# A change to a kernel

A Trainium2 kernel in raw Bass for eight cores. Each change is traced through the code before it is run; then its result is given, and at the end why.

## The inputs

From the reference program:

~~~python
kernel_name = 'mk_conv_seq_d4_conv_nchw16_3e5210'
~~~

The reference program's inputs, by name, type and shape, before any split over the cores:

~~~text
x: float32 [8, 16, 512, 512]
L0_conv_w1: float32 [16, 16, 3, 3]
L0_conv_b1: float32 [16]
L0_conv_w2: float32 [16, 16, 3, 3]
L0_conv_b2: float32 [16]
L1_conv_w1: float32 [16, 16, 3, 3]
L1_conv_b1: float32 [16]
L1_conv_w2: float32 [16, 16, 3, 3]
L1_conv_b2: float32 [16]
L2_conv_w1: float32 [16, 16, 3, 3]
L2_conv_b1: float32 [16]
L2_conv_w2: float32 [16, 16, 3, 3]
L2_conv_b2: float32 [16]
L3_conv_W1: float32 [1, 32]
L3_conv_b1: float32 [32]
L3_conv_W2: float32 [32, 16]
L3_conv_b2: float32 [16]
L3_conv_c: float32 []
L3_conv_L_multiplier: float32 []
L3_conv_init_L: float32 []
~~~

## The kernel

This version passes the check below.

~~~python
from contextlib import ExitStack
import numpy as np
import concourse.bass as bass
from concourse import mybir
ALU = mybir.AluOpType
ACT = mybir.ActivationFunctionType
F32 = mybir.dt.float32
CORES = 8
P = 128
IMAGES, CH, ROWS, COLS = 8, 16, 512, 512
Q = 32
HALF = 64
STEPS = 32
CONVS = 6
HIDDEN = 32
EPS = 1e-6
WIDTH = COLS + 2
PLANE = COLS // 2
TILES = 4
SHARED = (0, 2, 4)
TURNED = (0, 0, 1, 1, 0, 0, 1)
NEAR = (3, 3, 3, 2, 2, 3)
FAR = (5, 3, 4, 2, 5, 3)
SUMS = 3
PAIR_SUMS = 2
NEAR_SUMS = {0: 2, 2: 3, 4: 2}
LAG = 3.0
X_LAG = 1.3
def order():
    done, ended, jobs, now = [0] * CONVS, {}, [], 0.0
    while len(jobs) < CONVS * STEPS:
        best = None
        for c in range(CONVS):
            k, L = done[c], c + 1
            if k == STEPS or (c and done[c - 1] <= min(k + 1, STEPS - 1)):
                continue
            if L < CONVS and (k >= done[L] + NEAR[L] or k >= done[L] + FAR[L]):
                continue
            if L < CONVS and L % 2 == 0 and k >= done[L + 1] + FAR[L]:
                continue
            if c == 0 and k >= done[1] + FAR[0]:
                continue
            ready = ended[c - 1, min(k + 1, STEPS - 1)] + LAG if c else X_LAG * k
            if best is None or (max(ready, now), -c) < best[:2]:
                best = (max(ready, now), -c, c, k)
        start, _, c, k = best
        now = start + (0.83 if c in SHARED else 1.0) + (0.33 if c == CONVS - 1 else 0.0)
        ended[c, k] = now
        done[c] += 1
        jobs.append((c, k))
    return jobs
JOBS = order()
SHARED_TURNS = {job: n for n, job in enumerate(job for job in JOBS if job[0] in SHARED)}
WARMING = 4
REACH = 256 + 4 * (STEPS - 1) + 2
TABLE = REACH + COLS
SMALL = (("conv_bias", CONVS), ("w1", 1), ("b1", 1), ("out_bias", 1), ("scalars", 3))
LARGE = (("row_index", TILES * STEPS), ("w2", Q), ("distance", TABLE))
def parity(L, f):
    return (f + TURNED[L]) % 2
def seam(c, k, h, f):
    L, t = c + 1, parity(c + 1, f)
    if (h, f // 2) == (0, 0):
        first = 4 * k + 2 * t - 6 + L
        return first == -1 if L % 2 else first in (-2, 0)
    return L == CONVS and (h, f // 2, k, t) == (1, 1, STEPS - 1, 1)
def conv_kernel(nc, x, weights, small, large, out):
    with ExitStack() as ctx:
        def sb(name, shape, dt=F32):
            return ctx.enter_context(nc.sbuf_tensor(name, shape, dt))
        def sem(name):
            return ctx.enter_context(nc.semaphore(name))
        w_sb = [sb(f"w{c}", [P, 5 if c in SHARED else 3, 2, 2, Q]) for c in range(CONVS)]
        small_sb = sb("small_sb", [P, sum(n for _, n in SMALL)])
        large_sb = sb("large_sb", [P, sum(n for _, n in LARGE)])
        parts = {}
        for held, names in ((small_sb, SMALL), (large_sb, LARGE)):
            at = 0
            for name, n in names:
                parts[name] = held[:, at:at + n]
                at += n
        bias_sb, w1, b1, out_bias, scalars = (parts[n] for n, _ in SMALL)
        row_sb, w2, dist_sb = (parts[n] for n, _ in LARGE)
        nears = [sb(f"near{L}", [P, NEAR[L], 2, WIDTH]) for L in range(CONVS)]
        fars = [sb(f"far{L}", [P, FAR[L], 2, WIDTH]) for L in range(CONVS)]
        near_sums = {L: sb(f"near_sums{L}", [P, NEAR_SUMS[L], 2, PLANE]) for L in SHARED}
        far_sums = {L: sb(f"far_sums{L}", [P, PAIR_SUMS, 2, PLANE]) for L in SHARED}
        shared_sb = sb("shared_sb", [P, 2, 2, PLANE])
        hidden = sb("hidden", [P, TILES, COLS])
        magnitude = sb("magnitude", [P, 4])
        final_bias = sb("final_bias", [P, 1])
        kept = [None] + [nc.dram_tensor(f"kept{L}", (2, Q, 2, WIDTH), F32, kind="Internal").ap() for L in range(1, CONVS)]
        ps = ctx.enter_context(nc.psum_tensor("ps", [P, 8, COLS], F32))
        small_in, large_in = sem("small_in"), sem("large_in")
        weights_in = [sem(f"weights_in{c}") for c in range(CONVS)]
        x_near_in = [sem(f"x_near_in{i}") for i in range(NEAR[0])]
        x_far_in = [sem(f"x_far_in{i}") for i in range(FAR[0])]
        zeros_made, padded = sem("zeros_made"), sem("padded")
        prep_v, prep_a = sem("prep_v"), sem("prep_a")
        final_bias_made = sem("final_bias_made")
        hidden_made, hidden_read = sem("hidden_made"), sem("hidden_read")
        conv_done = [sem(f"conv_done{c}") for c in range(CONVS)]
        near_made = [None] + [sem(f"near_made{L}") for L in range(1, CONVS + 1)]
        far_made = [None] + [sem(f"far_made{L}") for L in range(1, CONVS)]
        next_in = [None] + [[sem(f"next_in{L}_{i}") for i in range(FAR[L])] for L in range(1, CONVS)]
        weights_made = {c: sem(f"weights_made{c}") for c in SHARED}
        near_sums_made = {c: sem(f"near_sums_made{c}") for c in SHARED}
        far_sums_made = {c: sem(f"far_sums_made{c}") for c in SHARED}
        shared_done, shared_read = sem("shared_done"), sem("shared_read")
        added = {c: sem(f"added{c}") for c in SHARED}
        kept_in = [None] + [sem(f"kept_in{L}") for L in range(1, CONVS)]
        out_stored = [sem(f"out_stored{i}") for i in range(FAR[4])]
        block = ctx.enter_context(nc.Block())
        def half(h):
            return slice(HALF * h, HALF * (h + 1))
        def quad(q):
            return slice(Q * q, Q * (q + 1))
        def near(L, k):
            return nears[L][:, k % NEAR[L], :, :]
        def far(L, k):
            return fars[L][:, k % FAR[L], :, :]
        def sums(j):
            at = 2 * (j % SUMS)
            return ps[:, at:at + 2, :]
        def next_done(L, k):
            return next_in[L][k % FAR[L]], 32 * (k // FAR[L] + 1)
        shared = ps[:, 2 * SUMS:2 * SUMS + 2, 0:PLANE]
        def by_parity(L, slot):
            if L in SHARED:
                return slot.rearrange("p s (o n) -> p s o n", o=2)[:, :, :, 0:PLANE]
            return slot[:, :, 1:COLS + 1].rearrange("p s (n o) -> p s o n", o=2)
        def sums_by_parity(j, c):
            if c in SHARED:
                return sums(j).rearrange("p s (o n) -> p s o n", o=2)
            return sums(j).rearrange("p s (n o) -> p s o n", o=2)
        @block.sync
        def _(sp):
            def hand_on(L, k):
                sp.wait_ge(far_made[L], k + 1)
                if k < STEPS - 1:
                    sp.wait_ge(near_made[L], k + 2)
                else:
                    sp.wait_ge(kept_in[L], 48 if L % 2 else 64)
                for i, q in enumerate((quad(TURNED[L]), quad(2 + TURNED[L]))):
                    src = near(L, k + 1)[q, :, :] if k < STEPS - 1 else kept[L][i]
                    sp.dma_start(far(L, k)[q, :, :], src).then_inc(next_in[L][k % FAR[L]], 16)
            def keep(L):
                src, dst = near(L, 0), kept[L]
                low, high = quad(TURNED[L]), quad(2 + TURNED[L])
                sp.wait_ge(near_made[L], 1)
                if L % 2 == 0:
                    for i, (q, other) in enumerate(((low, high), (high, low))):
                        sp.dma_start(dst[i, :, 0, :], src[q, 1, :]).then_inc(kept_in[L], 16)
                        sp.dma_start(dst[i, :, 1, :], src[other, 0, :]).then_inc(kept_in[L], 16)
                else:
                    sp.dma_start(dst[0], src[high, :, :]).then_inc(kept_in[L], 16)
                    sp.dma_start(dst[1, :, 0, :], src[low, 1, :]).then_inc(kept_in[L], 16)
                    sp.dma_start(dst[1, :, 1, :], src[low, 0, :]).then_inc(kept_in[L], 16)
            for k in range(3):
                sp.dma_start(near(0, k), x[k, 0]).then_inc(x_near_in[k], 16)
                sp.dma_start(far(0, k), x[k, 1]).then_inc(x_far_in[k], 16)
            sp.dma_start(w_sb[1][:, 0:3, :, :, :], weights[:, 1]).then_inc(weights_in[1], 16)
            sp.wait_ge(padded, 1)
            for c, k in JOBS:
                L = c + 1
                if L < CONVS and k == 0:
                    keep(L)
                if L < CONVS and k > 0:
                    hand_on(L, k - 1)
                if L < CONVS and k == STEPS - 1:
                    hand_on(L, k)
        @block.tensor
        def _(pe):
            def position(k, to):
                pe.wait_ge(hidden_made, k + 1)
                for f in range(TILES):
                    for h in range(2):
                        mm = pe.matmul(to[quad(f), h, :], w2[half(h), :], hidden[half(h), f, :],
                                       start=True, stop=False)
                mm.then_inc(hidden_read, 1)
            def wait_near(c, k):
                if c == 0:
                    pe.wait_ge(x_near_in[k % NEAR[0]], 16 * (k // NEAR[0] + 1))
                else:
                    pe.wait_ge(near_made[c], k + 1)
            def wait_far(c, k):
                if c == 0:
                    pe.wait_ge(x_far_in[k % FAR[0]], 16 * (k // FAR[0] + 1))
                else:
                    pe.wait_ge(*next_done(c, k))
            def wait_banks(j, c, k):
                if j >= SUMS:
                    before, at = JOBS[j - SUMS]
                    if before in SHARED:
                        pe.wait_ge(added[before], at + 1)
                    else:
                        pe.wait_ge(near_made[before + 1], at + 1)
                        if before % 2 == 0:
                            pe.wait_ge(far_made[before + 1], at + 1)
                if c in SHARED and SHARED_TURNS[c, k] > 0:
                    pe.wait_ge(shared_read, SHARED_TURNS[c, k])
            def columns(c):
                if c not in SHARED:
                    return [(i, i, 0, COLS, i == 0, i == 2) for i in range(3)]
                return [(0, PLANE, 0, PLANE, True, False), (3, PLANE + 1, 0, PLANE, False, True), None,
                        (4, 0, PLANE, PLANE, True, False), (2, 1, PLANE, PLANE, False, True)]
            def conv(j, c, k):
                to, L = sums(j), c + 1
                if k == 0:
                    pe.wait_ge(weights_in[c], 16)
                    if c in SHARED:
                        pe.wait_ge(weights_made[c], 1)
                wait_banks(j, c, k)
                if L == CONVS:
                    position(k, to)
                for n, step in enumerate(columns(c)):
                    for t in range(2):
                        if n == 0:
                            (wait_far if t else wait_near)(c, k)
                        if step is None:
                            pe.wait_ge(far_sums_made[c] if t else near_sums_made[c], k + 1)
                            src = far_sums[c][:, k % PAIR_SUMS, :, :] if t else near_sums[c][:, k % NEAR_SUMS[c], :, :]
                            i, first, at, count, start, stop = 1, 0, 0, PLANE, True, True
                        else:
                            src = far(c, k) if t else near(c, k)
                            i, first, at, count, start, stop = step
                        for f in range(TILES):
                            if parity(L, f) != t:
                                continue
                            for h in range(2):
                                end = 1 if seam(c, k, h, f) else 0
                                tile = shared[quad(f), h, :] if step is None else to[quad(f), h, at:at + count]
                                mm = pe.matmul(tile, w_sb[c][half(h), i, t, end, :],
                                               src[half(h), f // 2, first:first + count],
                                               start=start and L < CONVS, stop=stop)
                    if step is None:
                        mm.then_inc(shared_done, 1)
                mm.then_inc(conv_done[c], 1)
            pe.wait_ge(zeros_made, 1)
            for _ in range(WARMING):
                for f in range(TILES):
                    for h in range(2):
                        pe.matmul(ps[quad(f), 6 + h, :], hidden[half(h), 0, 0:Q], hidden[half(h), 0, :], start=True, stop=True)
            pe.wait_ge(padded, 1)
            for j, (c, k) in enumerate(JOBS):
                conv(j, c, k)
        @block.gpsimd
        def _(pool):
            def pair_sums(src, to):
                both = by_parity(0, src)
                return nc.gpsimd.tensor_tensor(to, both[:, :, 0, :], both[:, :, 1, :], ALU.add)
            def input_sums(k):
                if k >= NEAR_SUMS[0]:
                    pool.wait_ge(conv_done[0], k - NEAR_SUMS[0] + 1)
                pool.wait_ge(x_near_in[k % NEAR[0]], 16 * (k // NEAR[0] + 1))
                pair_sums(near(0, k), near_sums[0][:, k % NEAR_SUMS[0], :, :]).then_inc(near_sums_made[0], 1)
                pool.wait_ge(x_far_in[k % FAR[0]], 16 * (k // FAR[0] + 1))
                pair_sums(far(0, k), far_sums[0][:, k % PAIR_SUMS, :, :]).then_inc(far_sums_made[0], 1)
            def complete_sums(L, k):
                pool.wait_ge(*next_done(L, k))
                if k >= PAIR_SUMS:
                    pool.wait_ge(conv_done[L], k - PAIR_SUMS + 1)
                pair_sums(far(L, k), far_sums[L][:, k % PAIR_SUMS, :, :]).then_inc(far_sums_made[L], 1)
            for L in range(CONVS):
                at = slice(PLANE, WIDTH, PLANE + 1) if L in SHARED else slice(0, WIDTH, WIDTH - 1)
                if L > 0:
                    nc.gpsimd.memset(nears[L][:, :, :, at], 0.0)
                    last = nc.gpsimd.memset(fars[L][:, :, :, at], 0.0)
            last.then_inc(padded, 1)
            if 0 in SHARED:
                input_sums(0)
            for c, k in JOBS:
                L = c + 1
                if c == 0 and 0 in SHARED and k + 1 < STEPS:
                    input_sums(k + 1)
                if L in SHARED and k > 0:
                    complete_sums(L, k - 1)
                if L in SHARED and k == STEPS - 1:
                    complete_sums(L, k)
        @block.scalar
        def _(act):
            def prepare():
                act.wait_ge(prep_v, 5)
                nc.scalar.activation(dist_sb, dist_sb, ACT.Ln, bias=1.0).then_inc(prep_a, 1)
                nc.scalar.activation(row_sb, row_sb, ACT.Ln, bias=1.0).then_inc(prep_a, 1)
            def hidden_rows(k):
                if k == 0:
                    act.wait_ge(prep_v, 8)
                    act.wait_ge(prep_a, 2)
                else:
                    act.wait_ge(hidden_read, k)
                for f in range(TILES):
                    row = 256 * (f // 2) + 4 * k + 2 * parity(CONVS, f)
                    width = COLS if k == 0 else min(COLS, row + P + 2)
                    at, which = REACH - row, f * STEPS + k
                    made = nc.scalar.activation(hidden[:, f, 0:width], dist_sb[:, at:at + width], ACT.Relu,
                                                bias=b1, scale=row_sb[:, which:which + 1])
                made.then_inc(hidden_made, 1)
            def read_shared(c, k):
                n = SHARED_TURNS[c, k]
                act.wait_ge(shared_done, n + 1)
                if n >= 2:
                    before, at = list(SHARED_TURNS)[n - 2]
                    act.wait_ge(added[before], at + 1)
                nc.scalar.activation(shared_sb[:, n % 2, :, :], shared, ACT.Identity,
                                     bias=bias_sb[:, c:c + 1]).then_inc(shared_read, 1)
            def relu_level(j, c, k):
                L = c + 1
                to = near(L, k)[:, :, 1:COLS + 1]
                if c in SHARED:
                    read_shared(c, k)
                    act.wait_ge(added[c], k + 1)
                    nc.scalar.activation(to, to, ACT.Relu).then_inc(near_made[L], 1)
                    act.wait_ge(near_made[L], k + 1)
                else:
                    act.wait_ge(conv_done[c], k + 1)
                    if k >= NEAR[L]:
                        act.wait_ge(conv_done[L], k - NEAR[L] + 1)
                    if k == NEAR[L]:
                        act.wait_ge(kept_in[L], 48)
                    nc.scalar.activation(to, sums(j), ACT.Relu, bias=bias_sb[:, c:c + 1]).then_inc(near_made[L], 1)
                if k >= FAR[L]:
                    act.wait_ge(conv_done[L], k - FAR[L] + 1)
                if c in SHARED:
                    nc.scalar.activation(far(L, k)[:, :, 1:COLS + 1], to, ACT.Copy).then_inc(far_made[L], 1)
                else:
                    nc.scalar.activation(far(L, k)[:, :, 1:COLS + 1], sums(j), ACT.Relu,
                                         bias=bias_sb[:, c:c + 1]).then_inc(far_made[L], 1)
            def transfers(c, k):
                if c == 0 and k + NEAR[0] < STEPS:
                    act.wait_ge(conv_done[0], k + 1)
                    if 0 in SHARED:
                        act.wait_ge(near_sums_made[0], k + 1)
                    load_near(k + NEAR[0])
                if c == 0 and k < 2:
                    load_far(k + 3)
                    load_weights(k + 2)
                if c == 1 and k + FAR[0] < STEPS:
                    act.wait_ge(conv_done[0], k + 1)
                    act.wait_ge(near_made[2], k + 1)
                    if 0 in SHARED:
                        act.wait_ge(far_sums_made[0], k + 1)
                    load_far(k + FAR[0])
                if c == 1 and k == 1:
                    act.dma_start(large_sb[:, :], large).then_inc(large_in, 16)
                if c == 1 and 2 <= k < 4:
                    load_weights(k + 2)
                if c == 5:
                    act.wait_ge(near_made[6], k + 1)
                    act.dma_start(out[k], far(4, k)).then_inc(out_stored[k % FAR[4]], 16)
            def load_near(k):
                act.dma_start(near(0, k), x[k, 0]).then_inc(x_near_in[k % NEAR[0]], 16)
            def load_far(k):
                act.dma_start(far(0, k), x[k, 1]).then_inc(x_far_in[k % FAR[0]], 16)
            def load_weights(c):
                act.dma_start(w_sb[c][:, 0:3, :, :, :], weights[:, c]).then_inc(weights_in[c], 16)
            act.dma_start(w_sb[0][:, 0:3, :, :, :], weights[:, 0]).then_inc(weights_in[0], 16)
            act.dma_start(small_sb[:, :], small).then_inc(small_in, 16)
            act.wait_ge(zeros_made, 1)
            nc.scalar.activation(magnitude[:, 3:4], hidden[:, 0, 0:1], ACT.Ln, bias=1.0)
            act.wait_ge(small_in, 16)
            act.wait_ge(padded, 1)
            issued = 0
            for j, (c, k) in enumerate(JOBS):
                if c % 2 == 0:
                    relu_level(j, c, k)
                    for turn in JOBS[issued:j + 1]:
                        transfers(*turn)
                    issued = j + 1
                if c == 2 and k == 0:
                    prepare()
                if c == 4 and k == 0:
                    hidden_rows(0)
                if c == 5 and k + 1 < STEPS:
                    hidden_rows(k + 1)
            for turn in JOBS[issued:]:
                transfers(*turn)
            for i in range(FAR[4]):
                act.wait_ge(out_stored[i], 16 * ((STEPS - 1 - i) // FAR[4] + 1))
        @block.vector
        def _(dve):
            def prepare():
                dve.wait_ge(large_in, 16)
                product, abs_c, threshold = magnitude[:, 0:1], magnitude[:, 1:2], magnitude[:, 2:3]
                nc.vector.tensor_tensor(product, scalars[:, 1:2], scalars[:, 2:3], ALU.mult).then_inc(prep_v, 1)
                nc.vector.scalar_tensor_tensor(out=abs_c, in0=scalars[:, 0:1], scalar=-1.0, in1=scalars[:, 0:1],
                                               op0=ALU.mult, op1=ALU.max).then_inc(prep_v, 1)
                dve.wait_ge(prep_v, 2)
                nc.vector.scalar_tensor_tensor(out=threshold, in0=product, scalar=-1.0, in1=product,
                                               op0=ALU.mult, op1=ALU.max).then_inc(prep_v, 1)
                nc.vector.tensor_scalar(dist_sb, dist_sb, abs_c, None, ALU.mult).then_inc(prep_v, 1)
                dve.wait_ge(prep_v, 3)
                nc.vector.tensor_scalar(row_sb, row_sb, threshold, abs_c, ALU.max, ALU.mult).then_inc(prep_v, 1)
            def prepare_rows():
                dve.wait_ge(prep_a, 2)
                nc.vector.tensor_scalar(row_sb, row_sb, EPS, None, ALU.add).then_inc(prep_v, 1)
                dve.wait_ge(prep_v, 6)
                nc.vector.reciprocal(row_sb, row_sb).then_inc(prep_v, 1)
                dve.wait_ge(prep_v, 7)
                nc.vector.tensor_scalar(row_sb, row_sb, w1, None, ALU.mult).then_inc(prep_v, 1)
            def weight_sums(c):
                dve.wait_ge(weights_in[c], 16)
                a_b_c = w_sb[c].rearrange("p i t e n -> p i (t e n)")
                nc.vector.tensor_tensor(a_b_c[:, 3, :], a_b_c[:, 2, :], a_b_c[:, 1, :], ALU.subtract)
                nc.vector.tensor_tensor(a_b_c[:, 4, :], a_b_c[:, 0, :], a_b_c[:, 1, :],
                                        ALU.subtract).then_inc(weights_made[c], 1)
            def add_shared(j, c, k):
                L = c + 1
                dve.wait_ge(conv_done[c], k + 1)
                if k >= NEAR[L]:
                    dve.wait_ge(conv_done[L], k - NEAR[L] + 1)
                if k == NEAR[L]:
                    dve.wait_ge(kept_in[L], 48)
                dve.wait_ge(shared_read, SHARED_TURNS[c, k] + 1)
                both = shared_sb[:, SHARED_TURNS[c, k] % 2, :, :].unsqueeze(2).broadcast_to((P, 2, 2, PLANE))
                nc.vector.tensor_tensor(by_parity(L, near(L, k)), sums_by_parity(j, c), both,
                                        ALU.add).then_inc(added[c], 1)
            def residual_level(j, c, k):
                L = c + 1
                dve.wait_ge(conv_done[c], k + 1)
                if L == 2:
                    dve.wait_ge(x_far_in[k % FAR[0]], 16 * (k // FAR[0] + 1))
                else:
                    dve.wait_ge(*next_done(L - 2, k))
                if L < CONVS:
                    if k >= NEAR[L]:
                        dve.wait_ge(conv_done[L], k - NEAR[L] + 1)
                        dve.wait_ge(far_made[L], k - NEAR[L] + 1)
                    if k == NEAR[L]:
                        dve.wait_ge(kept_in[L], 64)
                else:
                    dve.wait_ge(conv_done[4], k + 1)
                old = by_parity(L - 2, far(L - 2, k))
                to = old if L == CONVS else by_parity(L, near(L, k))
                bias = final_bias[:, 0:1] if L == CONVS else bias_sb[:, c:c + 1]
                for strip in range(2):
                    part = nc.vector.scalar_tensor_tensor(
                        out=to[:, strip, :, :], in0=sums_by_parity(j, c)[:, strip, :, :], scalar=bias,
                        in1=old[:, strip, :, :], op0=ALU.add, op1=ALU.add)
                part.then_inc(near_made[L], 1)
                if L < CONVS:
                    if k >= FAR[L]:
                        dve.wait_ge(conv_done[L], k - FAR[L] + 1)
                        dve.wait_ge(near_made[L + 2], k - FAR[L] + 1)
                        if L == 4:
                            dve.wait_ge(out_stored[k % FAR[4]], 16 * (k // FAR[4]))
                    dve.wait_ge(near_made[L], k + 1)
                    nc.vector.tensor_copy(out=far(L, k)[:, :, 0:WIDTH - 1],
                                          in_=near(L, k)[:, :, 0:WIDTH - 1]).then_inc(far_made[L], 1)
                    if L in SHARED:
                        if k >= NEAR_SUMS[L]:
                            dve.wait_ge(conv_done[L], k - NEAR_SUMS[L] + 1)
                        both = by_parity(L, near(L, k))
                        nc.vector.tensor_tensor(near_sums[L][:, k % NEAR_SUMS[L], :, :], both[:, :, 0, :],
                                                both[:, :, 1, :], ALU.add).then_inc(near_sums_made[L], 1)
            nc.vector.memset(hidden[:, 0, :], 0.0).then_inc(zeros_made, 1)
            if 0 in SHARED:
                weight_sums(0)
            dve.wait_ge(small_in, 16)
            nc.vector.tensor_tensor(final_bias[:, :], bias_sb[:, 5:6], out_bias, ALU.add).then_inc(final_bias_made, 1)
            dve.wait_ge(padded, 1)
            dve.wait_ge(final_bias_made, 1)
            for j, (c, k) in enumerate(JOBS):
                if c % 2:
                    residual_level(j, c, k)
                elif c in SHARED:
                    add_shared(j, c, k)
                if c == 2 and k == 0:
                    prepare()
                if c == 3 and k == 0:
                    prepare_rows()
                if k == 0 and c + 1 in SHARED:
                    weight_sums(c + 1)
def tiles_of(w, c):
    w = np.transpose(w, (2, 3, 1, 0))
    L = c + 1
    pairs = np.zeros((2, 2, CH, 2, 2, 3, 2, CH), w.dtype)
    for shift in range(3):
        for pair, row_in, row_out, dy in ((0, 0, 0, 0), (0, 1, 0, 1), (0, 1, 1, 0),
                                          (1, 0, 0, 2), (1, 0, 1, 1), (1, 1, 1, 2)):
            pairs[pair, row_in, :, :, :, shift, row_out, :] = w[dy, shift][:, None, None, :]
    if L % 2:
        pairs[0, 1, :, :, 1, :, 1, :] = 0
        pairs[1, 0, :, :, 1, :, 0, :] = 0
    else:
        begins = (3 - L // 2) % 2
        pairs[0, 0, :, begins, 1, :, 0, :] = 0
        pairs[1, 1, :, 1 - begins, 1, :, 1, :] = 0
    quads = np.empty_like(pairs)
    for t in range(2):
        for pair in range(2):
            quads[(t + pair + TURNED[c]) % 2, :, :, t] = pairs[pair, :, :, t]
    return np.tile(quads.reshape(HALF, 2, 2, 3, Q).transpose(0, 3, 1, 2, 4), (2, 1, 1, 1, 1))
def kernel(**inputs):
    import concourse.bacc as bacc
    from concourse.bass_utils import run_bass_kernel_spmd
    a = {k: np.asarray(v) for k, v in inputs.items()}
    f32 = np.float32
    def placed(L):
        return np.arange(COLS) % 2 * (PLANE + 1) + np.arange(COLS) // 2 if L in SHARED else np.arange(COLS) + 1
    def tiled(v):
        def pairs(first):
            return np.roll(v, -first, 1).reshape(CH, 2, 2, STEPS, 2, 2, COLS).transpose(3, 1, 4, 5, 0, 2, 6)
        near = pairs(-6)
        far = np.array(near)
        far[:, :, 0] = pairs(-2)[:, :, 0]
        tiles = np.zeros((STEPS, 2, P, 2, WIDTH), v.dtype)
        for i, level in enumerate((near, far)):
            tiles[:, i, :, :, placed(0)] = level.reshape(STEPS, P, 2, COLS).transpose(3, 0, 1, 2)
        return tiles
    convs = [(a[f"L{n}_conv_w{i}"], a[f"L{n}_conv_b{i}"]) for n in range(3) for i in (1, 2)]
    w2 = np.zeros((2, 2, HIDDEN, 2, CH), f32)
    for e in range(2):
        w2[:, e, :, e, :] = a["L3_conv_W2"]
    group = P * np.arange(2)[:, None] + np.arange(2)
    distance = np.maximum(REACH + group.reshape(4, 1) - np.arange(TABLE), 0)
    f, k = np.arange(TILES)[:, None], np.arange(STEPS)
    rows = (256 * (f // 2) + 4 * k + 2 * parity(CONVS, f)).reshape(1, -1) + group.reshape(4, 1)
    constants = {
        "conv_bias": np.stack([np.tile(b, 8) for _, b in convs], 1),
        "w1": np.tile(a["L3_conv_W1"].reshape(HIDDEN), 4),
        "b1": np.tile(a["L3_conv_b1"], 4),
        "out_bias": np.tile(a["L3_conv_b2"], 8),
        "scalars": np.tile(np.stack([a["L3_conv_c"], a["L3_conv_L_multiplier"], a["L3_conv_init_L"]]), P),
        "row_index": np.repeat(rows.astype(f32), Q, 0),
        "w2": w2,
        "distance": np.repeat(distance.astype(f32), Q, 0),
    }
    shared = {
        "weights": np.stack([tiles_of(w, c) for c, (w, _) in enumerate(convs)], 1),
        "small": np.concatenate([constants[n].reshape(P, -1) for n, _ in SMALL], 1),
        "large": np.concatenate([constants[n].reshape(P, -1) for n, _ in LARGE], 1),
    }
    shared = {name: np.ascontiguousarray(v) for name, v in shared.items()}
    in_maps = [{"x": tiled(a["x"][n]), **shared} for n in range(CORES)]
    nc = bacc.Bacc("TRN2", target_bir_lowering=False, num_devices=1)
    aps = {name: nc.dram_tensor(name, v.shape, mybir.dt.from_np(v.dtype), kind="ExternalInput").ap()
           for name, v in in_maps[0].items()}
    out = nc.dram_tensor("out", (STEPS, P, 2, WIDTH), F32, kind="ExternalOutput").ap()
    conv_kernel(nc, out=out, **aps)
    results = run_bass_kernel_spmd(nc, in_maps, core_ids=list(range(CORES))).results
    images = [np.asarray(r["out"])[:, :, :, placed(4)].reshape(STEPS, 2, 2, 2, CH, 2, COLS)[:, :, ::-1 if TURNED[CONVS] else 1]
              .transpose(4, 1, 5, 0, 2, 3, 6).reshape(CH, ROWS, COLS) for r in results]
    return np.stack(images)
~~~

## The check

Each version is built for the chip and then run in the instruction-level simulator with its race detector on. The run must end, and the outputs must be finite and agree with the reference within bounds. A version can fail by a data race, a semaphore race, a deadlock, NaN or inf, wrong values, a read of memory that it has not written, or a refusal by the build. The simulator fills memory that was never written with NaN and refuses most reads of bytes that still belong to an earlier tile. The race detector takes semaphore waits and drains, with what follows from them, as order. Queue order serves between TensorE's matmuls and transposes, except in the row-tile case below; on another engine it does not order a compute instruction's write after an earlier compute instruction's read, whatever the distance. It also counts as data races, when nothing orders them, two engines on one PSUM bank and 32-partition quadrant, reads included; two matmuls from different row tiles of one tiling mode into one bank and quadrant; and two Pool instructions in which different Q7 cores both read or both write the same 16 partitions, the cores being counted from each operand's start partition. A wait on an engine's compute instruction covers its earlier compute instructions. Most reads of SBUF or PSUM bytes last written under another tensor's name are refused, padding included.

## Change 1, to the kernel above

~~~diff
--- before.py
+++ after.py
@@ -19,12 +19,12 @@
 TILES = 4
 SHARED = (0, 2, 4)
 TURNED = (0, 0, 1, 1, 0, 0, 1)
-NEAR = (3, 3, 3, 2, 2, 3)
+NEAR = (3, 3, 2, 2, 2, 3)
 FAR = (5, 3, 4, 2, 5, 3)
 SUMS = 3
 PAIR_SUMS = 2
-NEAR_SUMS = {0: 2, 2: 3, 4: 2}
-LAG = 3.0
+NEAR_SUMS = {0: 3, 2: 2, 4: 2}
+LAG = (2.0, 3.0, 3.0, 3.5, 2.5)
 X_LAG = 1.3
 def order():
     done, ended, jobs, now = [0] * CONVS, {}, [], 0.0
@@ -40,7 +40,7 @@
                 continue
             if c == 0 and k >= done[1] + FAR[0]:
                 continue
-            ready = ended[c - 1, min(k + 1, STEPS - 1)] + LAG if c else X_LAG * k
+            ready = ended[c - 1, min(k + 1, STEPS - 1)] + LAG[c - 1] if c else X_LAG * k
             if best is None or (max(ready, now), -c) < best[:2]:
                 best = (max(ready, now), -c, c, k)
         start, _, c, k = best
@@ -50,6 +50,8 @@
         jobs.append((c, k))
     return jobs
 JOBS = order()
+def by_pool(j, L):
+    return j < 25 or j >= 168
 SHARED_TURNS = {job: n for n, job in enumerate(job for job in JOBS if job[0] in SHARED)}
 WARMING = 4
 REACH = 256 + 4 * (STEPS - 1) + 2
@@ -124,7 +126,9 @@
             return ps[:, at:at + 2, :]
         def next_done(L, k):
             return next_in[L][k % FAR[L]], 32 * (k // FAR[L] + 1)
-        shared = ps[:, 2 * SUMS:2 * SUMS + 2, 0:PLANE]
+        def shared(n):
+            at = PLANE * (n % 2)
+            return ps[:, 2 * SUMS:2 * SUMS + 2, at:at + PLANE]
         def by_parity(L, slot):
             if L in SHARED:
                 return slot.rearrange("p s (o n) -> p s o n", o=2)[:, :, :, 0:PLANE]
@@ -161,11 +165,11 @@
                 sp.dma_start(far(0, k), x[k, 1]).then_inc(x_far_in[k], 16)
             sp.dma_start(w_sb[1][:, 0:3, :, :, :], weights[:, 1]).then_inc(weights_in[1], 16)
             sp.wait_ge(padded, 1)
-            for c, k in JOBS:
+            for j, (c, k) in enumerate(JOBS):
                 L = c + 1
                 if L < CONVS and k == 0:
                     keep(L)
-                if L < CONVS and k > 0:
+                if L < CONVS and k > 0 and not by_pool(j, L):
                     hand_on(L, k - 1)
                 if L < CONVS and k == STEPS - 1:
                     hand_on(L, k)
@@ -197,8 +201,8 @@
                         pe.wait_ge(near_made[before + 1], at + 1)
                         if before % 2 == 0:
                             pe.wait_ge(far_made[before + 1], at + 1)
-                if c in SHARED and SHARED_TURNS[c, k] > 0:
-                    pe.wait_ge(shared_read, SHARED_TURNS[c, k])
+                if c in SHARED and SHARED_TURNS[c, k] >= 2:
+                    pe.wait_ge(shared_read, SHARED_TURNS[c, k] - 1)
             def columns(c):
                 if c not in SHARED:
                     return [(i, i, 0, COLS, i == 0, i == 2) for i in range(3)]
@@ -229,7 +233,7 @@
                                 continue
                             for h in range(2):
                                 end = 1 if seam(c, k, h, f) else 0
-                                tile = shared[quad(f), h, :] if step is None else to[quad(f), h, at:at + count]
+                                tile = shared(SHARED_TURNS[c, k])[quad(f), h, :] if step is None else to[quad(f), h, at:at + count]
                                 mm = pe.matmul(tile, w_sb[c][half(h), i, t, end, :],
                                                src[half(h), f // 2, first:first + count],
                                                start=start and L < CONVS, stop=stop)
@@ -256,6 +260,12 @@
                 pair_sums(near(0, k), near_sums[0][:, k % NEAR_SUMS[0], :, :]).then_inc(near_sums_made[0], 1)
                 pool.wait_ge(x_far_in[k % FAR[0]], 16 * (k // FAR[0] + 1))
                 pair_sums(far(0, k), far_sums[0][:, k % PAIR_SUMS, :, :]).then_inc(far_sums_made[0], 1)
+            def hand_on(L, k):
+                pool.wait_ge(far_made[L], k + 1)
+                pool.wait_ge(near_made[L], k + 2)
+                for q in (quad(TURNED[L]), quad(2 + TURNED[L])):
+                    nc.gpsimd.tensor_copy(out=far(L, k)[q, :, :], in_=near(L, k + 1)[q, :, :]).then_inc(
+                        next_in[L][k % FAR[L]], 16)
             def complete_sums(L, k):
                 pool.wait_ge(*next_done(L, k))
                 if k >= PAIR_SUMS:
@@ -267,12 +277,15 @@
                     nc.gpsimd.memset(nears[L][:, :, :, at], 0.0)
                     last = nc.gpsimd.memset(fars[L][:, :, :, at], 0.0)
             last.then_inc(padded, 1)
+            pool.wait_ge(padded, 1)
             if 0 in SHARED:
                 input_sums(0)
-            for c, k in JOBS:
+            for j, (c, k) in enumerate(JOBS):
                 L = c + 1
                 if c == 0 and 0 in SHARED and k + 1 < STEPS:
                     input_sums(k + 1)
+                if L < CONVS and k > 0 and by_pool(j, L):
+                    hand_on(L, k - 1)
                 if L in SHARED and k > 0:
                     complete_sums(L, k - 1)
                 if L in SHARED and k == STEPS - 1:
@@ -302,7 +315,7 @@
                 if n >= 2:
                     before, at = list(SHARED_TURNS)[n - 2]
                     act.wait_ge(added[before], at + 1)
-                nc.scalar.activation(shared_sb[:, n % 2, :, :], shared, ACT.Identity,
+                nc.scalar.activation(shared_sb[:, n % 2, :, :], shared(n), ACT.Identity,
                                      bias=bias_sb[:, c:c + 1]).then_inc(shared_read, 1)
             def relu_level(j, c, k):
                 L = c + 1
~~~

### Trace

1. Hunks in order.
- Constants: `NEAR[2]` goes 3 to 2, `NEAR_SUMS` becomes `{0: 3, 2: 2, 4: 2}`, and `LAG` becomes a tuple indexed by `c - 1`.
- `order()`: only `ready` changes, so `JOBS` changes.
- `by_pool(j, L)` is new: it is true for j below 25 and from 168.
- `shared` becomes a function: banks 6 and 7, columns 0..255 for even n and 256..511 for odd n.
- `block.sync`: `hand_on(L, k - 1)` is skipped where `by_pool` holds.
- `wait_banks`: the `shared_read` wait goes from turn n's value n to n - 1, and applies from turn 2.
- `conv`: the middle step writes `shared(SHARED_TURNS[c, k])`.
- Pool: gains a `hand_on` with two 32-partition copies, each adding 16 to `next_in`, and a `padded` wait.
- ACT: `read_shared` reads `shared(n)`.

2. `LAG[c - 1]` is reached only if `c` is nonzero, so c - 1 runs 0..4 against five entries. The index is legal. First trips: (0,0) is the only candidate, because c = 1, k = 0 needs `done[0]` above min(1, 31) = 1. After one job `done[0]` is 1, so c = 1 is still refused. Jobs 0 and 1 are therefore (0,0) and (0,1), whatever the lags, and their shared turns are 0 and 1.

3. Space. near2 loses one slot of 2 × 514 × 4 = 4112 bytes per partition. near_sums0 gains 2048 bytes and near_sums2 loses 2048. SBUF shrinks. In PSUM, `ps` stays 8 banks of 512 fp32, and each shared tile is 256 columns inside one bank.

4. Question: are the two shared halves separate as far as PSUM is concerned? Bank index 6 + h is the same for both parities of n; only the column offset moves. For n = 0 the bytes are 0..1023 of banks 6 and 7, and for n = 1 they are 1024..2047 of the same banks. The addresses are disjoint but the banks are common. The Trainium skill's PSUM page says that two engines on one bank × quadrant collide even at disjoint columns, a TensorE write against a ScalarE read included, so the guard must go by bank.

5. Which order keeps ACT's read of turn 0 away from PE's write of turn 1? The read is `nc.scalar.activation(shared_sb[:, n % 2, :, :], shared(n), ...)` on 128 partitions. It starts once `shared_done` is at least 1 and raises `shared_read` to 1. PE at job 1 tests `SHARED_TURNS[c, k] >= 2`, which is 1 >= 2 and false, so there is no `shared_read` wait. `if j >= SUMS` is false as well, so no bank wait runs.
The other waits of that job are `x_near_in[1]`, `x_far_in[1]`, and `near_sums_made[0]` and `far_sums_made[0]` at 2.

6. Could one of those waits carry the read indirectly? Pool makes the sums in `input_sums(1)`. `k >= NEAR_SUMS[0]` is 1 >= 3 and false, so Pool waits only on the x loads. `x[1]` near and far are loaded by SP in its opening loop, with no dependence on ACT. Nothing in the chain passes through `shared_read`. ACT's wait on `shared_done` orders turn 0's matmuls before its read, not turn 1's matmuls after it. The read and the turn 1 write are unordered on all four quadrants of banks 6 and 7. The old code closed this pair with `wait_ge(shared_read, 1)`.

7. Middle trip: turn n at job j waits for `shared_read` n - 1, which covers reads of turns 0..n - 2. The read of turn n - 1 is covered only if another wait implies it. `wait_banks` on job j - 3 with `added[before]` implies it when turn n - 1 is at or before job j - 3. With shared turns commonly one or two jobs apart, the gap recurs. Job 1 needs no schedule argument, so the fault does not depend on this.

8. Would the overlap also corrupt sums? Each shared tile gets a single matmul with start and stop, since `parity(L, f)` selects one t. A `start` in the other half clears bits for the bank, but nothing there accumulates later. Data reuse of the same half is two turns apart and guarded by n - 1. Without a collision the values would be right, so this is not a wrong-values fault of its own.

9. Pool `hand_on`. It writes `far(L, k)[q]` after `far_made[L] >= k + 1`, and reads `near(L, k + 1)` after `near_made[L] >= k + 2`. Both operands are SBUF with equal partition starts of 0/32/64/96, which is legal for GpSimd. The two copies give 32 per slot turn, as the two DMAs did, so `next_done` still holds. For core shares, a copy starting at partition 32 uses cores 0 and 1 where a full-width instruction uses cores 2 and 3. The later `complete_sums` reads that result after `wait_ge(*next_done(L, k))`, a semaphore wait on the copies. The pads written by memset are covered by `pool.wait_ge(padded, 1)`. The Trainium skill does not forbid an increment of 16 on a compute instruction; it only says that DMAs must use 16 and that compute semaphores go by 1. This leaves a small doubt about the build.

10. Does any slot change lead to a hang? For `NEAR[2] = 2`, job (1,k) needs k below done[2] + 2 in `order()`, and (2,k) needs done[1] above k + 1, so done[1] = done[2] + 2 satisfies both. The DVE wait `conv_done[2] >= k - 1` at (1,k) refers to an earlier job, and the near_sums2 wait has the same form. Pool's hand-on at job (c,k) waits for `near_made[L]` of that job, as SP's did. Pool's later `input_sums` can lag behind it, but those waits also look at earlier jobs or at loads that follow from them. The first trips show no cycle.

11. Slot reuse of near(2): the writer of k waits for `conv_done[2] >= k - 1`, and that convolution waited on `next_done`. Pool's read of near(2, k - 2) for hand-on k - 3 is therefore ordered by PE's far wait. `far_made[2] >= k - 1` covers the copy. `kept_in[2]` at k = 2 covers the keep reads.

12. Weighing. The unordered pair in step 6, ACT reading turn 0 and PE writing turn 1 in banks 6 and 7, is present at job 1 for every schedule that `order()` can give, and it comes ahead of any hand-on hazard. The increment of 16 on Pool is a remote build doubt. The forecast is a data race by PSUM bank conflict.

Verdict before the run: it fails with a data race (chance of passing: 4 in 100).

### Result

The version failed with a data race.

~~~text
PsumBankConflict: PSUM bank conflict (core 0): PE WRITE(ps) and the earlier Activation READ(ps) both use PSUM bank 6, partitions 0-31, and nothing orders them: the earlier instruction is Activation instruction #4 and engine PE is only synchronized with Activation instructions through #0.
Prior Instruction I-8425 : ACT Activation wait:S[shared_done]>=1 out=[dt.float32@shared_sb_set:[[1024, 128], [1, 512]]] in=[dt.float32@ps_set+3072:[[4096, 128], [512, 2], [1, 256]], dt.float32@small_sb_set:[[12, 128], [1, 1]], 1, 0] func=ActivationFunctionType.Identity  update:S[shared_read]++1
Current Instruction I-679 :  PE Matmult wait:S[near_sums_made0]>=2 out=[dt.float32@ps_set+3328:[[4096, 32], [1, 256]]] in=[dt.float32@near_sums0_set+512:[[1536, 64], [1, 256]], dt.float32@w0_set+160:[[640, 64], [1, 32]]] start_tensor_calc=True stop_tensor_calc=True tile_size=(64, 32) tile_position=(0, 0) 
~~~

## Trying a fix

Steps 5 and 6 found it: ACT's #4 reads turn 0 (+3072), PE's I-679 writes turn 1 (+3328), both in bank 6, after only `near_sums_made0` >= 2. Both row tiles need separate banks, so turn n must await n reads. Likewise unguarded: `far_sums[0]` reuse, Pool copies against full-width sums.

~~~diff
--- before.py
+++ after.py
@@ -202,6 +202,6 @@
                         if before % 2 == 0:
                             pe.wait_ge(far_made[before + 1], at + 1)
-                if c in SHARED and SHARED_TURNS[c, k] >= 2:
-                    pe.wait_ge(shared_read, SHARED_TURNS[c, k] - 1)
+                if c in SHARED and SHARED_TURNS[c, k] > 0:
+                    pe.wait_ge(shared_read, SHARED_TURNS[c, k])
             def columns(c):
                 if c not in SHARED:
@@ -251,4 +251,5 @@
         @block.gpsimd
         def _(pool):
+            full_width = {}
             def pair_sums(src, to):
                 both = by_parity(0, src)
@@ -260,6 +261,10 @@
                 pair_sums(near(0, k), near_sums[0][:, k % NEAR_SUMS[0], :, :]).then_inc(near_sums_made[0], 1)
                 pool.wait_ge(x_far_in[k % FAR[0]], 16 * (k // FAR[0] + 1))
+                if k >= PAIR_SUMS:
+                    pool.wait_ge(conv_done[0], k - PAIR_SUMS + 1)
                 pair_sums(far(0, k), far_sums[0][:, k % PAIR_SUMS, :, :]).then_inc(far_sums_made[0], 1)
+                full_width["last"] = (far_sums_made[0], k + 1)
             def hand_on(L, k):
+                pool.wait_ge(*full_width["last"])
                 pool.wait_ge(far_made[L], k + 1)
                 pool.wait_ge(near_made[L], k + 2)
@@ -267,4 +272,5 @@
                     nc.gpsimd.tensor_copy(out=far(L, k)[q, :, :], in_=near(L, k + 1)[q, :, :]).then_inc(
                         next_in[L][k % FAR[L]], 16)
+                pool.wait_ge(*next_done(L, k))
             def complete_sums(L, k):
                 pool.wait_ge(*next_done(L, k))
@@ -272,4 +278,5 @@
                     pool.wait_ge(conv_done[L], k - PAIR_SUMS + 1)
                 pair_sums(far(L, k), far_sums[L][:, k % PAIR_SUMS, :, :]).then_inc(far_sums_made[L], 1)
+                full_width["last"] = (far_sums_made[L], k + 1)
             for L in range(CONVS):
                 at = slice(PLANE, WIDTH, PLANE + 1) if L in SHARED else slice(0, WIDTH, WIDTH - 1)
~~~

Turn n now follows all n earlier reads. `input_sums` guards its two far slots, which `NEAR_SUMS[0] = 3` left one convolution short. Waits on both sides of the quadrant copies separate cores 0 and 1 from the full-width shares. Every added wait looks at an earlier job or at Pool's own finished work, so no cycle appears. The main risks left are the increments of 16 on compute instructions and an ordering fault in the new `JOBS`. Chance of passing: 82 in 100.

The patched version passed the check.

The run confirms that the patched version passes, and nothing beyond the simulator: it was not run on a chip. The restored `shared_read` wait cures the reported fault. It gives up the overlap of a turn's ACT read with the next shared convolution, so alternating columns no longer double-buffer anything. The same wait just before the `step is None` matmuls would order the same pair and leave the matmuls of the earlier steps free of it; no run tested that. No run tested the `far_sums[0]` wait or the Pool waits alone, so neither is proven necessary.

## Why change 1 failed

The deciding rule is in the Trainium skill's PSUM page and in the stated check: two engines on one bank and quadrant need an order, even at disjoint columns. Before the change, `pe.wait_ge(shared_read, SHARED_TURNS[c, k])` gave it, from turn 1 on: each read finished before the next shared write.

A chip would be exposed too: the page measured a PSUM_COLLISION error and wrong data in colliding reads when the accesses overlap. Whether these two would overlap in time was not run.

The trace in hindsight. The forecast was right. Steps 4 to 6 decided it, and the message confirms their pair. Step 7's "commonly one or two jobs apart" was a guess, and the finding did not need it.

The trace missed a likely second fault, which no run has shown. With `NEAR_SUMS[0]` at 3, `input_sums(2)` makes no `conv_done[0]` wait, yet it rewrites `far_sums[0]` slot 0, which conv (0,0) reads. The old value 2 made that wait cover `PAIR_SUMS`. The patched version adds a wait there.

Step 9 raised the Q7 core shares but closed only `complete_sums` after its own copies, not copies beside other full-width sums. The patched version orders both sides of the copies. Step 9's doubt about adding 16 on a Pool copy is settled for this check: the failing version was built with it, and the patched version ran to the end with it.

To carry over. When a PSUM buffer is doubled by column offset, check whether both halves lie in one bank. If they do, and the quadrants are the same, one engine's read must still be ordered before the other's next write to either half.
